# A change to a kernel

A Trainium2 kernel in raw Bass. Each change is traced through the code before it is run; then its result is given, and at the end why.

## The inputs

From the reference program:

~~~python
kernel_name = 'mk_gps_d1_gnn_r16_641b1f'
~~~

The reference program's inputs, by name, type and shape:

~~~text
x: float32 [3125, 256]
src: int32 [50000]
dst: int32 [50000]
L0_gnn_w1: float32 [256, 256]
L0_gnn_b1: float32 [256]
L0_gnn_w2: float32 [256, 256]
L0_gnn_b2: float32 [256]
L0_mix_Wqkv: float32 [768, 256]
L0_mix_bqkv: float32 [768]
L0_mix_Wproj: float32 [256, 256]
L0_mix_bproj: float32 [256]
L0_mix_temperature: float32 [1, 8, 1, 1]
L0_ffn_gate_w: float32 [256, 16]
L0_ffn_gate_b: float32 [16]
L0_ffn_w1: float32 [16, 256, 512]
L0_ffn_b1: float32 [16, 512]
L0_ffn_w2: float32 [16, 512, 256]
L0_ffn_b2: float32 [16, 256]
L0_ffn_gamma: float32 [256]
L0_ffn_beta: float32 [256]
~~~

## The kernel

This version passes the check below. Parts that the changes do not touch are left out, as marked.

~~~python
import numpy as np
import concourse.bass as bass
from concourse import mybir
from contextlib import ExitStack
F32 = mybir.dt.float32
F16 = mybir.dt.float16
BF16 = mybir.dt.bfloat16
I32 = mybir.dt.int32
I16 = mybir.dt.int16
U32 = mybir.dt.uint32
ALU = mybir.AluOpType
ACT = mybir.ActivationFunctionType
AX = mybir.AxisListType
N, D, E = 3125, 256, 50000
P, T = 125, 25
G = 5
EC = E // P
SLOT = 128
EARLY = 160
# ... lines 20 to 25 stand in the diff
GB = 8
NBATCH = NQ // GB
H, DH = 8, 32
CH = 2 * P
CHUNKS = T // 2 + 1
HALVES = 2 * CHUNKS
NX, FF = 16, 512
NT = 64
BEHIND = [[], [], [0, 1], [2, 3], [4]]
VECTOR_ADDS = (3, 4)
MAGIC = 12582912.0
MID = 1562
SCALE2 = float(DH) ** 0.5
LN_EPS = 1e-5
assert NQ * SLOT >= E + NB * (SLOT - 1) - SLOT + 1 and NT * SLOT > 2 * N + NX * (SLOT - 1) - SLOT
class Region:
    def __init__(self, tensor, start=0, end=None):
        self.tensor, self.at, self.end = tensor, start, end
    def take(self, shape, dt=F32, parts=128):
        size = int(np.prod(shape))
        words = size if dt in (F32, I32, U32) else (size + 1) // 2
        view = self.tensor[0:parts, self.at:self.at + words]
        self.at += words
        assert self.end is None or self.at <= self.end, (self.at, self.end)
        if dt is not F32:
            view = view.bitcast(dt)
        if len(shape) == 2:
            view = view.rearrange("p (a b) -> p a b", a=shape[0])
        if len(shape) == 3:
            view = view.rearrange("p (a b c) -> p a b c", a=shape[0], b=shape[1])
        return view
class Chain:
    def __init__(self, eng, sem):
        self.eng, self.sem, self.base, self.n = eng, sem, 0, 0
    def add(self, ins):
        ins.then_inc(self.sem, 1)
        self.n += 1
    def wait(self):
        self.eng.wait_ge(self.sem, self.base + self.n)
# ... lines 65 to 70 left out
class Semaphores:
    def __init__(self, sem):
        self.x_in = sem("x_in")
        self.edges_in = sem("edges_in")
        self.gnn_in = sem("gnn_in")
        self.raw_in = sem("raw_in")
        self.proj_in = sem("proj_in")
        self.extra_in = sem("extra_in")
        self.bias_zero = sem("bias_zero")
        self.bias_in = sem("bias_in")
        self.gate_in = sem("gate_in")
        self.b1_in = sem("b1_in")
        self.w_in = sem("w_in")
        self.late_in = sem("late_in")
        self.consts = sem("consts")
        self.preps = sem("preps")
        self.wT_mm = sem("wT_mm")
        self.dve_chain = sem("dve_chain")
        self.pool_chain = sem("pool_chain")
        self.act_chain = sem("act_chain")
        self.apart = sem("apart")
        self.ln_stats = sem("ln_stats")
        self.rstd_sd = sem("rstd_sd")
        self.xn_ready = sem("xn_ready")
        self.xnT_mm = sem("xnT_mm")
        self.xnT_ready = sem("xnT_ready")
        self.l1_mm = sem("l1_mm")
        self.h_ready = sem("h_ready")
        self.m_mm = sem("m_mm")
        self.m_evac = sem("m_evac")
        self.bias_split = sem("bias_split")
        self.ones_ok = sem("ones_ok")
        self.qkv_mm = sem("qkv_mm")
        self.qkv_evac = sem("qkv_evac")
        self.xn_row_ok = sem("xn_row_ok")
        self.sq_ok = sem("sq_ok")
# ... lines 107 to 112 stand in the diff
        self.col_gap_ok = sem("col_gap_ok")
        self.col_val_ok = sem("col_val_ok")
        self.sort_key_ok = sem("sort_key_ok")
        self.col_mm = sem("col_mm")
        self.sorted_ok = sem("sorted_ok")
        self.hot_src_ok = sem("hot_src_ok")
        self.agg_mm = sem("agg_mm")
        self.agg_add = sem("agg_add")
        self.mix_const_ok = sem("mix_const_ok")
        self.kd_ok = sem("kd_ok")
        self.kd_ps_ok = sem("kd_ps_ok")
        self.pairs_too_ok = sem("pairs_too_ok")
        self.selT_mm = sem("selT_mm")
        self.selT_ok = sem("selT_ok")
        self.k_sq_ok = sem("k_sq_ok")
        self.k_row_ok = sem("k_row_ok")
        self.v_row_ok = sem("v_row_ok")
        self.diag_mm = sem("diag_mm")
        self.pairs_ok = sem("pairs_ok")
        self.head_mm = sem("head_mm")
        self.bias_ok = sem("bias_ok")
        self.kvT_ok = sem("kvT_ok")
        self.kvT_mm = sem("kvT_mm")
        self.kv_ok = sem("kv_ok")
        self.q_row_ok = sem("q_row_ok")
        self.q_high_ok = sem("q_high_ok")
        self.q_rest_ok = sem("q_rest_ok")
        self.q_mid_ok = sem("q_mid_ok")
        self.split_ok = sem("split_ok")
        self.q_partsT_mm = sem("q_partsT_mm")
        self.qT_ok = sem("qT_ok")
        self.qnT_mm = sem("qnT_mm")
        self.q_ld_ok = sem("q_ld_ok")
        self.gram_mm = sem("gram_mm")
        self.den_terms_ok = sem("den_terms_ok")
        self.den_mm = sem("den_mm")
# ... lines 149 to 195 left out
def program(nc, x, src, dst, gnn_w1, gnn_b1, gnn_w2, gnn_b2, Wqkv, bqkv, Wproj, bproj, temperature,
            gate_w, gate_b, ffn_w1, ffn_b1, ffn_w2, ffn_b2, gamma, beta, out):
    ctx = ExitStack()
    with ctx:
        def sb(name, words):
            return ctx.enter_context(nc.sbuf_tensor(name, [128, words], F32))
        def sem(name):
            return ctx.enter_context(nc.semaphore(name))
        x_buf = sb("x_buf", T * D)
        node_buf = sb("node_buf", T * D)
        big = sb("big", NX * 2048)
        mid = sb("mid", 4352)
        const = Region(sb("const", 3288), 0, 3288)
# ... lines 209 to 212 left out
        iota_q = const.take([NQ], F16)
        iota_r = const.take([128], F16)
        iota_x = const.take([NX])
        tri = const.take([P], parts=P)
        tri_in = const.take([NB], parts=NB)
        ones = const.take([P])
# ... lines 219 to 227 left out
        mv = const.take([T, 2], parts=P)
        rstd = const.take([T], parts=P)
# ... lines 230 to 243 left out
        nodeT = Region(const.tensor, edges_at, edges_at + 3 * NQ).take([2, 2, P])
        c = Region(const.tensor, edges_at, edges_at + 3 * NQ)
# ... lines 246 to 259 left out
        c.at = max(c.at, edges_at + 4 * P)
# ... lines 261 to 265 left out
        m = Region(mid, 0, 4352)
# ... lines 267 to 273 left out
        m = Region(mid, 4 * D, 10 * D)
# ... lines 275 to 277 left out
        m = Region(mid, 4 * D, 4352)
# ... lines 279 to 281 left out
        m = Region(mid, 0, 4352)
        hot_x = m.take([NX, 2 * T], parts=P)
        run_x = m.take([NX, 2 * T], parts=P)
        hot_qx = m.take([2 * T, NT], F16, parts=P)
        m = Region(node_buf, 0, T * D)
        hot_rx = m.take([2 * T, 128], F16, parts=P)
        val_qx = m.take([2 * T, 2, NT], F16, parts=P)
        m = Region(mid, 0, 4352)
        tok_rows = m.take([4, D])
        tokT = m.take([2, 2, 128])
        w1_turn = [m.take([2 * FF])]
        hidT = m.take([2, 4, 128])
        y_rows = m.take([2, D])
        m = Region(node_buf, 0, T * D)
        b2_x = m.take([NX, D])
        gamma_bc = m.take([D], parts=P)
        beta_bc = m.take([D], parts=P)
        w1_turn.append(m.take([2 * FF]))
        experts = big[:, :].rearrange("p (e n) -> p e n", e=NX)
        m = Region(big, 0, NX * 2048)
        pick0 = m.take([T, D], parts=P)
        pick1 = m.take([T, D], parts=P)
        own = m.take([T, D], parts=P)
        b = Region(big, 0, NX * 2048)
        qkv = b.take([T, 3 * D], parts=P)
        phase = b.at
        src_i = b.take([EC], I32, parts=P)
        dst_i = b.take([EC], I32, parts=P)
        loc_f = b.take([EC], parts=P)
        bkt_h = b.take([EC], F16, parts=P)
        pos = b.take([EC], parts=P)
        slot_q = b.take([EC], parts=P)
        slot_r = b.take([EC], parts=P)
        val_dst = b.take([EC], parts=P)
        pow_loc = b.take([EC], parts=P)
        cnt = b.take([NB], parts=P)
        n_tiles = b.take([NB], parts=P)
        incl = b.take([NB], parts=P)
        off = b.take([NB], parts=P)
# ... lines 321 to 330 stand in the diff
        col_gap = [b.take([128], F16, parts=P) for _ in range(2)]
        past_end = b.take([NQ], parts=NB)
        neg_slot_r = src_i.bitcast(F32)
        neg_val = dst_i.bitcast(F32)
        slot_bits, slot_low, slot_exp, slot_odd, slot_high = [big[:, sorting + NQ * k:sorting + NQ * (k + 1)].bitcast(I32)
                                                              for k in range(5)]
        slot_pair = big[:, sorting + NQ * 5:sorting + NQ * 6]
        b.at = sort_end = max(after, b.at)
        norm = b.take([T, 2 * H], parts=P)
        features = b.at
        xnT = b.take([G, 2, P])
        hT = b.take([2, P])
        m_rows = b.take([G, D], parts=P)
# ... lines 344 to 350 stand in the diff
        b = Region(big, phase, sort_end)
        msgs = [big[:, 3 * D * k + D:3 * D * k + 2 * D] for k in range(2 * GB)]
        hot_src = big[:, 0:2 * GB * 3 * D].rearrange("p (a k c) -> p a k c", a=2, k=GB)[:, :, :, 2 * D:2 * D + 128]
        kv = b.take([2, 4, 128])
        kv_lin = b.take([2, 128])
        kv_diag = b.take([2, 128])
        gram = b.take([2, 128])
        k_total = b.take([2])
        v_total = b.take([2])
        head_block = b.take([128])
        den_const = b.take([128], BF16, parts=1)
        den_ones = b.take([CH], BF16, parts=1)
        bucket_pack = b.take([NQ // 4], parts=1)
        bucket_words = b.take([NQ // 4], I32, parts=1)
        q_lin = b.take([2, CH])
        q_sq = b.take([2, CH])
        den_terms = b.take([2, CH])
        den_rcp = b.take([2, CH])
        assert b.at <= sort_end
        b = Region(big, features, NX * 2048)
        pairs = b.take([H, 512], parts=P)
        kd = b.take([2, H, 48], parts=P)
        k_v_rows = b.take([2, 2, 257], parts=P)
        k_sq = b.take([2, 128], parts=P)
        b.at = features
        q_pairs = b.take([2, 4, CH])
        q_row = b.take([2, D], parts=P)
        q_rest = b.take([2, D], parts=P)
        q_parts = b.take([2, H, 3 * DH], BF16, parts=P)
        qT = b.take([2, 4 * CH], BF16, parts=96)
        mixT = b.take([2, CH])
        kvT = big[:, features:features + 1024].rearrange("p (a n) -> p a n", a=2)
        bank = [ctx.enter_context(nc.psum_tensor(f"bank{i}", [128, 512], F32)) for i in range(8)]
        def bview(i, a, c, parts=128, at=0):
            return bank[i][0:parts, at:at + a * c].rearrange("p (a c) -> p a c", a=a)
        lin_ps = [bank[2][:, 0:257], bank[3][:, 0:257]]
        diag_ps = [bank[2][:, 257:385], bank[3][:, 257:385]]
        sort_ps = bank[1][:, 0:NQ]
        ranks = bank[1][0:P, 0:EC]
# ... lines 390 to 394 left out
        iota_ps = bank[7][:, 0:NQ // 2].bitcast(F16)
# ... lines 396 to 419 left out
        def at(t, tiles):
            return isinstance(t, int) and t in tiles
# ... lines 422 to 429 left out
        def _(sp):
# ... lines 431 to 442 left out
            sp.dma_start(src_i, src.rearrange("(p e) -> p e", e=EC)).then_inc(s.edges_in, 16)
            sp.dma_start(dst_i, dst.rearrange("(p e) -> p e", e=EC)).then_inc(s.edges_in, 16)
# ... lines 445 to 487 left out
                for lo, hi in ((0, 112), (112, P)):
                    sp.dma_start(tiled(out)[lo:hi, rows, :], pick0[lo:hi, rows, :]).then_inc(s.stored, 16)
            sp.wait_ge(s.stored, 32 * (T // G))
        @block.gpsimd
        def _(pool):
            chain = Chain(pool, s.pool_chain)
            def zero(ap):
                chain.add(pool.memset(ap, 0.0))
            zero(ident)
            zero(tri)
            zero(tri_in)
            zero(head_mask)
            pool.memset(ones, 1.0)
            pool.memset(eps_t, LN_EPS)
            chain.add(pool.memset(pair_w, 0.5 / N))
            pool.iota(iota_q, [[1, NQ]], base=0, channel_multiplier=0, allow_small_or_imprecise_dtypes=True)
            pool.iota(iota_r, [[1, 128]], base=0, channel_multiplier=0, allow_small_or_imprecise_dtypes=True)
            pool.iota(iota_x, [[1, NX]], base=0, channel_multiplier=0, allow_small_or_imprecise_dtypes=True)
            pool.iota(tok_val, [[1, T], [0, 2]], base=-MID, channel_multiplier=T, allow_small_or_imprecise_dtypes=True)
            pool.iota(tok_pick, [[0, T], [1, 2]], base=1, channel_multiplier=0, allow_small_or_imprecise_dtypes=True)
            chain.wait()
            pool.affine_select(out=ident, in_=ident, compare_op=ALU.not_equal, fill=1.0, base=0,
                               pattern=[[-1, 128]], channel_multiplier=1)
            pool.affine_select(out=tri, in_=tri, compare_op=ALU.is_ge, fill=1.0, base=0,
                               pattern=[[-1, P]], channel_multiplier=1)
            pool.affine_select(out=tri_in, in_=tri_in, compare_op=ALU.is_gt, fill=1.0, base=0,
                               pattern=[[-1, NB]], channel_multiplier=1)
            def alone(ins):
                chain.add(ins)
                chain.wait()
            alone(pool.memset(trash_pad, 0.0))
            for h in range(4):
                alone(pool.memset(head_mask[32 * h:32 * h + 32, h:h + 1], 1.0))
            alone(pool.memset(pair_w[96:128, 3:4], 0.25 / N))
            pool.tensor_copy(ident_h, ident).then_inc(s.consts, 1)
            alone(pool.memset(one_rows, 0.0))
# ... lines 524 to 530 stand in the diff
                for k in range(4):
                    v = selw[32 * k:32 * k + 32, :].rearrange("p (d i) -> p d i", i=32)
                    alone(pool.affine_select(out=v, in_=v, compare_op=ALU.not_equal, fill=1.0, base=base,
                                             pattern=[[step, 16], [-1, 32]], channel_multiplier=1))
            pool.tensor_copy(sel.rearrange("p a b -> p (a b)"), selw).then_inc(s.preps, 1)
            pool.wait_ge(s.extra_in, 16 * len(EXTRA))
            pool.tensor_tensor(bsum_bc, bsum_bc, bproj_bc, ALU.add).then_inc(s.preps, 1)
            pool.tensor_scalar(temp_t, temp_t, SCALE2, None, ALU.mult).then_inc(s.preps, 1)
            def halve(t):
                part = sq.rearrange("p (h d) -> p h d", h=2 * H)
                pool.wait_ge(s.sq_ok, t + 1)
                for w in (16, 8, 4, 2):
                    chain.add(pool.tensor_tensor(part[:, :, 0:w], part[:, :, 0:w], part[:, :, w:2 * w], ALU.add))
                    chain.wait()
                pool.tensor_tensor(norm[:, bass.ds(t, 1), :].rearrange("p a h -> p (a h)").unsqueeze(2),
                                   part[:, :, 0:1], part[:, :, 1:2], ALU.add).then_inc(s.norm_part, 1)
            def front(g):
                for j in range(G):
                    t = g * G + j
                    if not at(t, (0,)):
                        halve(t - 1)
            front(0)
            with pool.Fori(1, T // G) as g:
                chain.enter(g, 1, 4 * G)
                front(g)
            chain.leave(T // G - 1)
            halve(T - 1)
            for j in range(G):
                pool.wait_ge(m_out[j], 16 * (T // G))
            chain.add(pool.memset(k_v_rows[:, :, :, 256:257], 1.0))
            chain.wait()
            pool.memset(trash_pad, 0.0).then_inc(s.mix_const_ok, 1)
            pool.wait_ge(s.preps, 3)
            pool.wait_ge(s.norm_ok, 1)
            pool.wait_ge(s.qkv_mm, T)
            pool.tensor_copy(sel_f, sel).then_inc(s.mix_const_ok, 1)
            def k_features(t, turn):
# ... lines 568 to 575 left out
                pool.tensor_tensor(k[:, :, 0:DH], heads, by.broadcast_to([P, H, DH]), ALU.mult)
                pool.tensor_tensor(k[:, :, DH:48], heads[:, :, 0:16], by.broadcast_to([P, H, 16]), ALU.mult).then_inc(s.kd_ok, 1)
                pool.wait_ge(s.kd_ok, t + 1)
                for h in range(5):
                    if h % 4 == 0 and not at(t, (0,)):
                        pool.wait_ge(s.head_mm, t * 2 + h // 4 - 1)
                    pool.tensor_tensor(pairs[:, h, :].rearrange("p (d i) -> p d i", i=DH),
                                       k[:, h, 0:DH].unsqueeze(1).broadcast_to([P, 16, DH]),
# ... lines 584 to 588 left out
            pool.tensor_copy(head_block.rearrange("p (h e) -> p h e", h=4),
                             head_mask.unsqueeze(2).broadcast_to([128, 4, DH])).then_inc(s.mix_const_ok, 1)
# ... lines 591 to 603 left out
            pool.tensor_tensor(val_qx[:, :, 1, :], hot_qx, tok_pick.rearrange("p t k -> p (t k)").unsqueeze(2).broadcast_to([P, 2 * T, NT]),
# ... lines 605 to 626 left out
            pool.wait_ge(s.beta_ok, T)
            for t in range(T):
                pool.wait_ge(s.fin_norm, t + 1)
                pool.tensor_tensor(pick0[:, t, :], pick0[:, t, :], gamma_bc, ALU.mult).then_inc(s.fin_gamma, 1)
                if t % G not in VECTOR_ADDS:
                    pool.wait_ge(s.fin_gamma, t + 1)
                    pool.tensor_tensor(pick0[:, t, :], pick0[:, t, :], x_sb[:, t, :], ALU.add).then_inc(s.fin_ok, 1)
        @block.scalar
        def _(act):
            act.wait_ge(s.consts, 1)
            def root(lo, hi, n):
                act.wait_ge(s.ln_stats, n)
                act.activation(rstd[:, lo:hi], mv[:, lo:hi, 1], ACT.Sqrt, bias=eps_t).then_inc(s.rstd_sd, 1)
            root(0, G, 1)
            def evac_xnT(g, j):
                t = g * G + j
                act.wait_ge(s.xnT_mm, t + 1)
                act.activation(xnT[:, j, :, :], bview(0, 2, P), ACT.Copy).then_inc(s.xnT_ready, 1)
            def squares(t):
                act.wait_ge(s.qkv_evac, t + 1)
                if not at(t, (0,)):
                    act.wait_ge(s.norm_part, t)
                apart(act)
                act.activation(sq, qkv[:, bass.ds(t, 1), 0:2 * D].rearrange("p a c -> p (a c)"), ACT.Square).then_inc(s.sq_ok, 1)
            def norm_roots(lo, hi):
                act.wait_ge(s.norm_part, hi)
                act.activation(norm[:, lo:hi, 0:H], norm[:, lo:hi, 0:H], ACT.Sqrt, scale=SCALE2)
                act.activation(norm[:, lo:hi, H:2 * H], norm[:, lo:hi, H:2 * H], ACT.Sqrt).then_inc(s.norm_root, 1)
            def column_gap(n, buffer, i):
                if not at(i, range(RING)):
                    act.wait_ge(s.col_mm, i - (RING - 1))
                if not at(n, (0, 1)):
                    act.wait_ge(s.col_val_ok, n - 1)
                act.activation(col_gap[buffer], iota_r[0:P, :], ACT.Square,
                               bias=neg_slot_r[:, bass.ds(i, 1)]).then_inc(s.col_gap_ok, 1)
            def column_value(n, buffer, i, slot):
# ... lines 663 to 668 stand in the diff
                todo = [(tile * 5 + k, tile * 16 + FRONT_ACT[k]) for tile, k in todo]
                if todo and todo[0][0] == 0:
                    act.wait_ge(s.sort_key_ok, 1)
                for n, i in todo:
                    column_gap(n, n % 2, i)
                for n, i in todo:
                    column_value(n, n % 2, i, i % RING)
            def front(g, rows_follow):
                for j in range(G):
                    t = g * G + j
                    act.wait_ge(s.l1_mm, t + 1)
                    for k in range(2):
                        last = act.activation(hT[:, k, :], bview(2 + j % 2, 2, P)[:, k, :], ACT.Relu, bias=gnn_b1T[:, k:k + 1])
                    last.then_inc(s.h_ready, 1)
                    early(t, 1, 2)
                    if rows_follow:
                        act.activation(node[:, bass.ds(t + G, 1), :].rearrange("p a c -> p (a c)"),
                                       x_sb[:, bass.ds(t + G, 1), :].rearrange("p a c -> p (a c)"), ACT.Identity,
                                       scale=rstd[:, bass.ds(t + G, 1)], bias=shift[:, bass.ds(t + G, 1)]).then_inc(s.xn_row_ok, 1)
                    if j < G - 1:
                        evac_xnT(g, j + 1)
                    elif not at(g, (T // G - 1,)):
                        evac_xnT(g + 1, 0)
                    early(t, 3)
                    act.wait_ge(s.qkv_mm, t + 1)
                    for half in range(2):
                        last = act.activation(qkv[:, bass.ds(t, 1), 384 * half:384 * half + 384].rearrange("p a c -> p (a c)"),
                                              bank[5 + half][0:P, 0:384], ACT.Copy)
                    last.then_inc(s.qkv_evac, 1)
                    early(t, 4)
                    act.wait_ge(s.m_mm, t + 1)
                    if not at(g, (0,)):
                        act.wait_ge(m_out[j], g * 16)
                    act.activation(m_rows[:, j, :], bank[4][0:P, 0:D], ACT.Copy).then_inc(s.m_evac, 1)
# ... lines 703 to 709 stand in the diff
            evac_xnT(0, 0)
            for k in range(4):
                act.wait_ge(s.wT_mm, k + 1)
                got = bview(4 + k, 4, 128)
                if k < 3:
                    for i in range(2):
                        last = act.activation(wqkvT[:, :, (2 * k + i) * 128:(2 * k + i + 1) * 128],
                                              got[:, 2 * i:2 * i + 2, :], ACT.Copy)
                else:
                    for i in range(2):
                        last = act.activation(wprojT[:, :, i * 128:(i + 1) * 128], got[:, 2 * i:2 * i + 2, :], ACT.Copy)
                last.then_inc(s.act_chain, 1)
            act.wait_ge(s.gnn_in, 32)
            act.wait_ge(s.bias_in, 16 * len(SMALL))
            front(0, False)
            act.wait_ge(s.ln_stats, 3)
            for g in range(1, T // G):
                front(g, g < T // G - 1)
            squares(T - 1)
            norm_roots(T - G, T)
            act.wait_ge(s.mix_const_ok, 1)
            def k_rows(t, turn):
                act.wait_ge(s.kd_ok, t + 1)
                if not at(t, (0, 1)):
                    act.wait_ge(s.pairs_too_ok, t * 3 - 3)
                act.activation(kd_ps[turn], kd[:, turn, 5:8, :], ACT.Copy).then_inc(s.kd_ps_ok, 1)
                if not at(t, (0, 1)):
                    act.wait_ge(s.diag_mm, t - 1)
                act.activation(k_v_rows[:, turn, :, 0:128].rearrange("p g (h d) -> p g h d", h=4),
                               kd[:, turn, :, 0:DH].rearrange("p (g h) d -> p g h d", g=2), ACT.Copy).then_inc(s.k_row_ok, 1)
                if not at(t, (0, 1)):
                    act.wait_ge(s.head_mm, t * 2 - 2)
                act.activation(k_v_rows[:, turn, :, 128:256],
                               qkv[:, bass.ds(t, 1), 2 * D:3 * D].rearrange("p a (g c) -> p (a g) c", g=2),
                               ACT.Copy).then_inc(s.v_row_ok, 1)
# ... lines 745 to 764 left out
            act.activation(selT, bview(7, 4, 128), ACT.Copy).then_inc(s.selT_ok, 1)
            def q_high(u, j):
# ... lines 767 to 770 left out
                act.activation(q_parts[:, j, :, 0:DH], q_row[:, j, :].rearrange("p (h d) -> p h d", h=H),
                               ACT.Copy).then_inc(s.q_high_ok, 1)
            def q_mid(u, j):
                act.wait_ge(s.q_rest_ok, u * 2 + j + 1)
                act.activation(q_parts[:, j, :, DH:2 * DH], q_rest[:, j, :].rearrange("p (h d) -> p h d", h=H),
                               ACT.Copy).then_inc(s.q_mid_ok, 1)
            def q_columns(u, g, tiles):
# ... lines 778 to 781 left out
                act.activation(qT[:, g, 0:4 * P * tiles].rearrange("p (h j n) -> p h j n", h=4, j=tiles),
                               q_partsT_ps[:, :, 0:tiles, 0:P], ACT.Copy).then_inc(s.qT_ok, 1)
            def q_terms(u, g, tiles):
# ... lines 785 to 789 left out
                act.activation(q_lin[:, g, 0:P * tiles], bank[6][:, 0:P * tiles], ACT.Copy)
# ... lines 791 to 832 left out
            def xn2T_of(g, turn, j):
# ... lines 834 to 837 left out
                act.activation(xn2T[:, (turn + j) % 2, :, :], bview(3 + (turn + j) % 2, 2, P), ACT.Copy).then_inc(s.xn2T_ok, 1)
            def node_columns(t):
# ... lines 840 to 842 left out
                act.activation(nodeT[:, t % 2, :, :], bview(7, 2, P), ACT.Copy).then_inc(s.nodeT_ok, 1)
            def second_pass(g, turn):
# ... lines 845 to 859 left out
                act.activation(rstd[:, 0:G], mv[:, 0:G, 1], ACT.Sqrt, bias=eps_t).then_inc(s.ln2_root, 1)
# ... lines 861 to 865 left out
            act.activation(b1T, bank[7][:, 0:NX * 4], ACT.Copy).then_inc(s.act_route_ok, 1)
# ... lines 867 to 891 left out
            for g in range(T // G):
                act.wait_ge(s.fin_stats, g + 1)
                act.activation(rstd[:, g * G:g * G + G], mv[:, g * G:g * G + G, 1], ACT.Sqrt, bias=eps_t).then_inc(s.fin_root, 1)
                act.wait_ge(s.fin_shift, g + 1)
                for t in range(G * g, G * g + G):
                    act.activation(pick0[:, t, :], pick1[:, t, :], ACT.Identity, scale=rstd[:, t:t + 1],
                                   bias=fin_shift[:, t:t + 1]).then_inc(s.fin_norm, 1)
        @block.vector
        def _(dve):
            chain = Chain(dve, s.dve_chain)
            def step(ins):
                chain.add(ins)
                chain.wait()
            def moments(lo, hi):
# ... lines 906 to 910 left out
                for t in range(lo, hi):
                    last = dve.bn_aggr(mv[:, t, :], stats[:, t, :])
                last.then_inc(s.ln_stats, 1)
            def inverse(lo, hi, n):
                dve.wait_ge(s.rstd_sd, n)
                step(dve.reciprocal(rstd[:, lo:hi], rstd[:, lo:hi]))
            def normalise(lo, hi):
                for t in range(lo, hi):
                    dve.tensor_scalar(node[:, t, :], x_sb[:, t, :], mv[:, t, 0:1], rstd[:, t:t + 1],
                                      ALU.subtract, ALU.mult).then_inc(s.xn_ready, 1)
            def split_bias():
                dve.wait_ge(s.bias_in, 16 * len(SMALL))
                rows = bias_bc[0:96, :]
                step(dve.tensor_copy(bias_parts, rows))
                step(dve.tensor_tensor(rows, rows, bias_parts, ALU.subtract))
                dve.tensor_copy(bias_parts[32:64, :], rows[32:64, :])
                step(dve.tensor_copy(bias_parts[64:96, :], rows[64:96, :]))
                step(dve.tensor_tensor(rows[64:96, :], rows[64:96, :], bias_parts[64:96, :], ALU.subtract))
                dve.tensor_copy(bias_parts[64:96, :], rows[64:96, :]).then_inc(s.bias_split, 1)
            def encode():
                high, rest, even, frac = slot_q, slot_r, pos, val_dst
                dve.tensor_scalar(pow_loc.bitcast(I32), loc_f, 2.0 ** 24, 2.0 ** 23, ALU.mult, ALU.add)
                step(dve.tensor_scalar(high, dst_i, 2048.0, 2048.0, ALU.is_ge, ALU.mult))
                step(dve.tensor_tensor(rest, dst_i, high, ALU.subtract))
                chain.add(dve.tensor_scalar(high, high, -2.0 / 2048.0, 1.0, ALU.mult, ALU.add))
                step(dve.tensor_scalar(even, rest, 1024.0, None, ALU.is_ge))
                chain.add(dve.tensor_tensor(pow_loc, pow_loc, high, ALU.mult))
                step(dve.scalar_tensor_tensor(frac, even, -1024.0, rest, ALU.mult, ALU.add))
                step(dve.tensor_scalar(frac, frac, 1.0 / 1024.0, 1.0, ALU.mult, ALU.add))
                step(dve.scalar_tensor_tensor(val_dst, even, 1.0, frac, ALU.add, ALU.mult))
                step(dve.tensor_scalar(neg_val, val_dst, -1.0, None, ALU.mult))
            dve.memset(bias_bc[0:96, :], 0.0).then_inc(s.bias_zero, 1)
            moments(0, G)
            inverse(0, G, 1)
            normalise(0, 2)
            split_bias()
            normalise(2, G)
            dve.wait_ge(s.edges_in, 32)
            step(dve.tensor_scalar(loc_f, src_i, 0.5, 1.0 / T, ALU.add, ALU.mult))
            step(dve.tensor_scalar(loc_f, loc_f, -0.5, MAGIC, ALU.add, ALU.add))
# ... lines 951 to 968 stand in the diff
            half = (SLOT - 1) / 2.0
            for dst_, src_ in ((n_tiles, total), (n_col, col)):
                chain.add(dve.tensor_scalar(dst_, src_, half, 1.0 / SLOT, ALU.add, ALU.mult))
            chain.wait()
            for dst_ in (n_tiles, n_col):
                chain.add(dve.tensor_scalar(dst_, dst_, MAGIC, None, ALU.add))
            chain.wait()
            chain.add(dve.tensor_scalar(n_tiles, n_tiles, MAGIC, None, ALU.subtract))
            dve.tensor_scalar(n_col, n_col, MAGIC, None, ALU.subtract).then_inc(s.sort_rows_ok, 1)
            chain.wait()
            step(dve.tensor_tensor_scan(incl, ones[0:P, 0:NB], n_tiles, 0.0, ALU.mult, ALU.add))
            step(dve.tensor_tensor(incl, incl, n_tiles, ALU.subtract))
            step(dve.scalar_tensor_tensor(off, incl, float(SLOT), before, ALU.mult, ALU.add))
            chain.add(dve.tensor_copy(bank[7][:, 0:NQ // 2], iota_q.bitcast(F32)))
# ... lines 983 to 994 stand in the diff
            step(dve.scalar_tensor_tensor(slot_r, slot_q, -float(SLOT), pos, ALU.mult, ALU.add))
            dve.tensor_scalar(neg_slot_r, slot_r, -1.0, None, ALU.mult).then_inc(s.sort_key_ok, 1)
            def columns(first, place, count, per, on_act):
                for c in range(count):
                    hot_q, hot_d = col_hot[(place + c) % RING]
                    col = lambda a: a[:, bass.ds(first + c, 1)]
                    if not (isinstance(first, int) and first + c < RING):
                        dve.wait_ge(s.col_mm, first + c - (RING - 1))
                    if (place + c) % per not in on_act:
                        dve.tensor_scalar(hot_d, iota_ps[0:P, 0:128], col(slot_r), col(val_dst), ALU.is_equal, ALU.mult)
                    dve.tensor_scalar(hot_q, iota_ps[0:P, :], col(slot_q), col(pow_loc), ALU.is_equal,
                                      ALU.mult).then_inc(s.col_hot_ok, 1)
            def norms(lo, hi, n):
                dve.wait_ge(s.norm_root, n)
                part = norm[:, lo:hi, :]
                step(dve.tensor_scalar(part, part, 1e-12, None, ALU.max))
                step(dve.reciprocal(part, part))
                dve.tensor_tensor(part[:, :, 0:H], part[:, :, 0:H], temp_t.unsqueeze(1).broadcast_to([P, hi - lo, H]), ALU.mult)
                dve.tensor_scalar(part[:, :, H:2 * H], part[:, :, H:2 * H], SCALE2 ** 0.5, None, ALU.mult).then_inc(s.norm_ok, 1)
            columns(0, 0, EARLY - 16, 16, FRONT_ACT)
            norms(0, T - G, 1)
            columns(EARLY - 16, EARLY - 16, 16, 16, FRONT_ACT)
            dve.wait_ge(s.sort_mm, 2)
            step(dve.tensor_copy(ends, bank[5][0:NB, 0:1]))
            dve.tensor_scalar(past_end, iota_q[0:NB, :], ends, None, ALU.is_ge).then_inc(s.sort_rows_ok, 1)
            dve.wait_ge(s.sort_mm, 3)
            dve.tensor_scalar(edge_bucket, bank[5][0:1, 0:NQ], float(NB - 1), None, ALU.min).then_inc(s.sort_rows_ok, 1)
            dve.wait_ge(s.sort_rows_ok, 4)
            norms(T - G, T, 2)
            def pair_product(t, turn, j):
                dve.wait_ge(s.kd_ps_ok, t + 1)
                if not at(t, (0,)):
                    dve.wait_ge(s.head_mm, t * 2)
                dve.tensor_tensor(pairs[:, 5 + j, :].rearrange("p (d i) -> p d i", i=DH),
                                  kd[:, turn, 5 + j, 0:DH].unsqueeze(1).broadcast_to([P, 16, DH]),
                                  windows(kd_ps[turn][:, j, 1:DH + 1], 16, 1), ALU.mult).then_inc(s.pairs_too_ok, 1)
            def sorted_list():
                dve.wait_ge(s.col_mm, EC)
# ... lines 1033 to 1049 left out
            def hot_batch(n, turn):
                dve.tensor_tensor(hot_src[:, turn, :, :], iota_r.unsqueeze(1).broadcast_to([128, GB, 128]),
                                  edge_loc[:, bass.ds(n * GB, GB)].unsqueeze(2).broadcast_to([128, GB, 128]),
                                  ALU.is_equal).then_inc(s.hot_src_ok, 1)
            def buckets(word):
# ... lines 1055 to 1057 left out
                return [nc.s_assert_within((w // 32 ** k) % 32, 0, NB - 1, skip_runtime_bounds_check_because="clamped to the last bucket when packed")
# ... lines 1059 to 1076 left out
            mask = head_mask.unsqueeze(2).broadcast_to([128, 4, DH])
# ... lines 1078 to 1089 left out
            for g in range(2):
                dve.wait_ge(s.kvT_mm, g + 1)
                dve.scalar_tensor_tensor(kv[:, g, :, :], bview(4 * g, 4, 128), 1.0, pair_w.unsqueeze(2).broadcast_to([128, 4, 128]),
                                         ALU.mult, ALU.mult).then_inc(s.kv_ok, 1)
            def q_rows(u, j):
                if not at(u, (0,)):
                    dve.wait_ge(s.qnT_mm, u * 2)
                dve.tensor_tensor(
                    q_row[:, j, :].rearrange("p (h d) -> p h d", h=H),
                    qkv[:, bass.ds(u * 2 + j, 1), 0:D].rearrange("p a (h d) -> p (a h) d", h=H),
                    norm[:, bass.ds(u * 2 + j, 1), 0:H].rearrange("p a h -> p (a h)").unsqueeze(2).broadcast_to([P, H, DH]),
# ... lines 1101 to 1125 left out
            def kv_diagonals():
                for g in range(2):
# ... lines 1128 to 1130 left out
                    chain.wait()
                    dve.tensor_tensor(by_head(kv_diag[:, g, :]), by_head(a_neg[:, g, :]), mask, ALU.mult)
            def add_bias(u, tiles):
                rows = x_sb[:, bass.ds(u * 2, tiles), :]
                dve.tensor_tensor(rows, rows, bsum_bc.unsqueeze(1).broadcast_to([P, tiles, D]), ALU.add).then_inc(s.bias_ok, 1)
# ... lines 1136 to 1192 left out
            chain.wait()
# ... lines 1194 to 1217 left out
            def choose(g):
                dve.wait_ge(s.gate_mm, g * G + G)
                dve.tensor_tensor(logits, bview(5, G, NX, P), gate_b_bc.unsqueeze(1).broadcast_to([P, G, NX]),
# ... lines 1221 to 1226 left out
                chain.wait()
# ... lines 1228 to 1231 left out
                chain.wait()
                dve.tensor_copy(score[:, bass.ds(g * G, G), :], top_val[:, :, 0:2])
                chain.add(dve.tensor_copy(choice[:, bass.ds(g * G, G), :], top_idx[:, :, 0:2]))
                chain.wait()
            def second_pass(g, turn):
# ... lines 1237 to 1248 left out
                chain.wait()
                apart(dve)
                for j in range(G):
                    last = dve.bn_aggr(mv[:, j, :], stats[:, j, :])
# ... lines 1253 to 1256 left out
                chain.add(dve.reciprocal(rstd[:, 0:G], rstd[:, 0:G]))
                chain.wait()
# ... lines 1259 to 1261 left out
                for j in range(G):
                    t = g * G + j
                    rows = x_sb[:, bass.ds(t, 1), :].rearrange("p a c -> p (a c)")
                    dve.tensor_scalar(xn2[:, turn, j, :], rows, mv[:, j, 0:1], rstd[:, j:j + 1], ALU.subtract,
# ... lines 1266 to 1283 left out
            step(dve.tensor_tensor(hot_x, iota_x[0:P, :].unsqueeze(2).broadcast_to([P, NX, 2 * T]),
                                   pick.unsqueeze(1).broadcast_to([P, NX, 2 * T]), ALU.is_equal))
            step(dve.tensor_tensor_scan(run_x.rearrange("p e c -> p (e c)"), ones[0:P, 0:1].broadcast_to([P, NX * 2 * T]),
# ... lines 1287 to 1295 left out
            chain.wait()
            for dst_ in (tiles_x, col_x):
                chain.add(dve.tensor_scalar(dst_, dst_, MAGIC, None, ALU.add))
            chain.wait()
            chain.add(dve.tensor_scalar(tiles_x, tiles_x, MAGIC, None, ALU.subtract))
            dve.tensor_scalar(col_x, col_x, MAGIC, None, ALU.subtract).then_inc(s.route_rows_ok, 1)
            chain.wait()
            step(dve.tensor_tensor_scan(incl_x, ones[0:P, 0:NX], tiles_x, 0.0, ALU.mult, ALU.add))
            step(dve.tensor_tensor(incl_x, incl_x, tiles_x, ALU.subtract))
            step(dve.scalar_tensor_tensor(off_x, incl_x, float(SLOT), bank[7][0:P, 64:64 + NX], ALU.mult, ALU.add))
            step(dve.scalar_tensor_tensor(off_x, off_x, -1.0, last_slot, ALU.add, ALU.subtract))
            step(dve.tensor_tensor(run_x, run_x, off_x.unsqueeze(2).broadcast_to([P, NX, 2 * T]), ALU.add))
# ... lines 1308 to 1312 left out
            step(dve.scalar_tensor_tensor(slot_rx, slot_qx, -float(SLOT), pos_x, ALU.mult, ALU.add))
            wide = lambda v, n: v.unsqueeze(2).broadcast_to([P, 2 * T, n])
            dve.tensor_tensor(hot_qx, iota_q[0:P, 0:NT].unsqueeze(1).broadcast_to([P, 2 * T, NT]), wide(slot_qx, NT),
                              ALU.is_equal).then_inc(s.route_rows_ok, 1)
            dve.wait_ge(s.route_rows_ok, 4)
            dve.tensor_tensor(val_qx[:, :, 0, :], hot_qx, wide(tok_val.rearrange("p t k -> p (t k)"), NT), ALU.mult)
            for c in range(0, 2 * T, 2 * G):
                dve.tensor_tensor(hot_rx[:, c:c + 2 * G, :], iota_r[0:P, :].unsqueeze(1).broadcast_to([P, 2 * G, 128]),
                                  slot_rx[:, c:c + 2 * G].unsqueeze(2).broadcast_to([P, 2 * G, 128]),
                                  ALU.is_equal).then_inc(s.tok_hot_ok, 1)
# ... lines 1323 to 1330 left out
            chain.add(dve.tensor_scalar(tok_expert, bank[6][0:1, 64:64 + NT], float(NX - 1), None, ALU.min))
            dve.wait_ge(s.route_mm, 3)
            ids, picks = bank[5][:, 0:NT], bank[5][:, NT:2 * NT]
            dve.tensor_scalar(tok_gather, ids, float(MID), None, ALU.add)
            dve.wait_ge(s.pool_route_ok, 1)
            step(dve.scalar_tensor_tensor(unused, picks, 0.0, trash.rearrange("p a b -> p (a b)"), ALU.is_equal, ALU.mult))
            step(dve.scalar_tensor_tensor(out_row, picks, float(N), unused, ALU.mult, ALU.add))
            dve.scalar_tensor_tensor(tok_scatter, ids, float(MID - N), out_row, ALU.add, ALU.add).then_inc(s.tok_ok, 1)
# ... lines 1339 to 1376 left out
            def shift_of(g):
                dve.wait_ge(s.fin_root, g + 1)
                tiles = slice(G * g, G * g + G)
                step(dve.reciprocal(rstd[:, tiles], rstd[:, tiles]))
                dve.scalar_tensor_tensor(fin_shift[:, tiles], mv[:, tiles, 0], -1.0, rstd[:, tiles], ALU.mult,
# ... lines 1382 to 1387 left out
            for g in range(T // G):
# ... lines 1389 to 1399 left out
                for t in tiles:
                    last = dve.bn_aggr(mv[:, t, :], stats[:, t, :])
# ... lines 1402 to 1410 left out
        def _(pe):
# ... lines 1412 to 1425 left out
            def columns(first, place, count, values):
                for c in range(count):
# ... lines 1428 to 1431 left out
                    group = dict(start=at(first, (0,)) and c == 0, stop=at(first, (EC - count,)) and c == count - 1)
# ... lines 1433 to 1486 left out
            mm(bank[7][0:P, 0:NB], tri, cnt, start=True, stop=True)
            mm(bank[7][0:P, 64:64 + NB], ones[0:P, :], cnt, start=True, stop=True)
            mm(bank[7][0:NB, 128:129], cnt, ones[0:P, 0:1], start=True, stop=True).then_inc(s.sort_mm, 1)
# ... lines 1490 to 1495 left out
            mm(bank[5][0:NB, 0:1], tri_in, n_col, start=True, stop=True).then_inc(s.sort_mm, 1)
# ... lines 1497 to 1529 left out
            mm(bank[5][0:1, 0:NQ], ones[0:NB, 0:1], past_end, start=True, stop=True).then_inc(s.sort_mm, 1)
# ... lines 1531 to 1745 left out
            mm(bank[7][0:P, 128:128 + NX], ones[0:P, :], count_x, start=True, stop=True)
            mm(bank[7][0:NX, 192:193], count_x, ones[0:P, 0:1], start=True, stop=True).then_inc(s.route_mm, 1)
# ... lines 1748 to 1757 left out
            mm(bank[6][0:1, 64:64 + NT], ones[0:NX, 0:1], past_x, start=True, stop=True).then_inc(s.route_mm, 1)
# ... lines 1759 to 1820 left out
~~~

## The check

Each version is built for the chip and then run in the instruction-level simulator with its race detector on. The run must end, and the outputs must be finite and agree with the reference within bounds. A version can fail by a data race, a semaphore race, a deadlock, NaN or inf, wrong values, a read of memory that it has not written, or a refusal by the build. The simulator fills memory that was never written with NaN and refuses most reads of bytes that still belong to an earlier tile.

## Change 1, to the kernel above

~~~diff
--- before.py
+++ after.py
@@ -20,6 +20,7 @@
 PER = 10
 RING = 10
 FRONT_ACT = (2, 5, 8, 11, 14)
+COUNT_TILES = (2, 3, 4)
 KEY_ACT = (1, 3, 5, 7, 9)
 NB = T
 NQ = 416
@@ -107,6 +108,8 @@
         self.norm_part = sem("norm_part")
         self.norm_root = sem("norm_root")
         self.norm_ok = sem("norm_ok")
+        self.bucket_hot_ok = sem("bucket_hot_ok")
+        self.bucket_cnt_ok = sem("bucket_cnt_ok")
         self.sort_rows_ok = sem("sort_rows_ok")
         self.sort_mm = sem("sort_mm")
         self.col_hot_ok = sem("col_hot_ok")
@@ -321,10 +324,12 @@
         n_col = b.take([1], parts=NB)
         ends = b.take([1], parts=NB)
         shift = b.take([T], parts=P)
+        late_qkv = Region(big, (T - 7) * 3 * D, T * 3 * D)
+        bucket_hot = late_qkv.take([NB, EC], F16, parts=P)
         sorting = b.at
-        wave_hot = b.take([G, EC], F16, parts=P)
-        wave_at = b.at
-        wave_pos = b.take([G, EC], parts=P)
+        count_out = b.take([G, EC], F16, parts=P)
+        selw_at = b.at
+        selw = b.take([512])
         after = b.at
         b.at = sorting
         col_hot = [(b.take([NQ], BF16, parts=P), b.take([128], F16, parts=P)) for _ in range(RING)]
@@ -344,7 +349,6 @@
         bias_parts = b.take([4 * D], BF16, parts=96)
         one_rows = b.take([128], BF16, parts=96)
         raw_w = b.take([8, D])
-        wave_pos_flat = big[:, wave_at:wave_at + 512]
         bproj_bc = b.take([D], parts=P)
         raw_flat = raw_w.rearrange("p a b -> p (a b)")
         sq = raw_flat[0:P, 0:512]
@@ -524,7 +528,6 @@
             for k in range(3):
                 pool.memset(one_rows[32 * k:32 * k + 1, :], 1.0).then_inc(s.ones_ok, 1)
                 pool.wait_ge(s.ones_ok, k + 1)
-            selw = wave_pos_flat
             chain.add(pool.memset(selw, 0.0))
             chain.wait()
             for base, step in ((0, 0), (-1, -1), (31, -1)):
@@ -663,6 +666,12 @@
                 act.wait_ge(s.col_gap_ok, n + 1)
                 act.activation(col_hot[slot][1], col_gap[buffer], ACT.Relu, scale=neg_val[:, bass.ds(i, 1)],
                                bias=val_dst[:, bass.ds(i, 1)]).then_inc(s.col_val_ok, 1)
+            def counts(k):
+                for n in range(G):
+                    act.wait_ge(s.bucket_hot_ok, k * G + n + 1)
+                    last = act.activation(count_out[:, n, :], bucket_hot[:, k * G + n, :], ACT.Copy,
+                                          accum_out=cnt[:, k * G + n:k * G + n + 1])
+                last.then_inc(s.bucket_cnt_ok, 1)
             def early(t, *picks):
                 first = T - EARLY // 16
                 todo = [(t + (k == 5) - first, k % 5) for k in picks if first <= t + (k == 5) < T]
@@ -703,7 +712,9 @@
                     early(t, 5)
                     if not at(t, (0,)):
                         squares(t - 1)
-                    if at(t, (3,)):
+                    if t in COUNT_TILES:
+                        counts(COUNT_TILES.index(t))
+                    if at(t, (4,)):
                         root(G, T, 2)
                     if at(t, (T - 3,)):
                         norm_roots(0, T - G)
@@ -951,18 +962,19 @@
             step(dve.tensor_scalar(loc_f, loc_f, MAGIC, None, ALU.subtract))
             step(dve.scalar_tensor_tensor(bkt_h, loc_f, -float(T), src_i, ALU.mult, ALU.add))
             encode()
+            counted = G * len(COUNT_TILES)
+            for n in range(counted):
+                dve.tensor_scalar(bucket_hot[:, n, :], bkt_h, float(n), None, ALU.is_equal).then_inc(s.bucket_hot_ok, 1)
+            for n in range(counted, NB):
+                last = dve.tensor_scalar(bucket_hot[:, n, :], bkt_h, float(n), 0.0, ALU.is_equal, ALU.add,
+                                         accum_out=cnt[:, n:n + 1])
+            chain.add(last)
             moments(G, T)
-            for w in range(NB // G):
-                for j in range(G):
-                    last = dve.tensor_scalar(wave_hot[:, j, :], bkt_h, float(w * G + j), 0.0, ALU.is_equal, ALU.add,
-                                             accum_out=cnt[:, w * G + j:w * G + j + 1])
-                chain.add(last)
-                chain.wait()
-                if w == 0:
-                    inverse(G, T, 2)
-                    dve.scalar_tensor_tensor(shift[:, G:T], mv[:, G:T, 0], -1.0, rstd[:, G:T], ALU.mult,
-                                             ALU.mult).then_inc(s.ln_stats, 1)
-                    normalise(G, 2 * G)
+            inverse(G, T, 2)
+            dve.scalar_tensor_tensor(shift[:, G:T], mv[:, G:T, 0], -1.0, rstd[:, G:T], ALU.mult,
+                                     ALU.mult).then_inc(s.ln_stats, 1)
+            normalise(G, 2 * G)
+            dve.wait_ge(s.bucket_cnt_ok, len(COUNT_TILES))
             dve.memset(pos, 0.0).then_inc(s.sort_rows_ok, 1)
             dve.wait_ge(s.sort_mm, 1)
             before, total, col = bank[7][0:P, 0:NB], bank[7][0:P, 64:64 + NB], bank[7][0:NB, 128:129]
@@ -983,12 +995,9 @@
             step(dve.tensor_scalar(off, off, -1.0, None, ALU.add))
             for w in range(NB // G):
                 for j in range(G):
-                    last = dve.tensor_scalar(wave_hot[:, j, :], bkt_h, float(w * G + j), None, ALU.is_equal)
-                step(last)
-                for j in range(G):
-                    step(dve.tensor_tensor_scan(ranks, ones[0:P, 0:1].broadcast_to([P, EC]), wave_hot[:, j, :],
+                    step(dve.tensor_tensor_scan(ranks, ones[0:P, 0:1].broadcast_to([P, EC]), bucket_hot[:, w * G + j, :],
                                                 off[:, w * G + j:w * G + j + 1], ALU.mult, ALU.add))
-                    step(dve.copy_predicated(pos, wave_hot[:, j, :].bitcast(I16), ranks))
+                    step(dve.copy_predicated(pos, bucket_hot[:, w * G + j, :].bitcast(I16), ranks))
             step(dve.tensor_scalar(slot_q, pos, -half, 1.0 / SLOT, ALU.add, ALU.mult))
             step(dve.tensor_scalar(slot_q, slot_q, MAGIC, None, ALU.add))
             step(dve.tensor_scalar(slot_q, slot_q, MAGIC, None, ALU.subtract))
~~~

### Trace

1. Hunks in diff order:
- `COUNT_TILES = (2, 3, 4)` is added.
- Semaphores `bucket_hot_ok` and `bucket_cnt_ok` are added.
- `bucket_hot` [25, 400] F16 goes into `late_qkv`, over the last seven tiles of `qkv`. `wave_hot` and `wave_pos` give way to `count_out` [5, 400] F16 and `selw` [512].
- `wave_pos_flat` and the `selw = wave_pos_flat` line go.
- ScalarE gains `counts(k)`: five Copy activations with `accum_out` into `cnt`.
- In `front`, `counts` is called at t = 2, 3, 4, and `root(G, T, 2)` moves from t = 3 to t = 4.
- VectorE writes all 25 one-hots, counts buckets 15 to 24 itself, then runs moments, inverse, shift, normalise, and a wait on `bucket_cnt_ok`.
- The rank scans read `bucket_hot`.

2. Does `bucket_hot` fit? `late_qkv` runs from 18 * 768 = 13824 to 19200 words. 25 * 400 halves are 5000 words, ending at 18824. The assertion in `take` holds.

3. Does the sorting area still hold? EC = 400, so `count_out` is 1000 words and `selw` 512, making `after` = sorting + 1512 (formerly + 3000). The second layout is 10 * (208 + 64) + 2 * 64 + 416 = 3264 words, so `sort_end` is that maximum in both versions. `selw` starts at sorting + 1000, exactly the old `wave_at`; its address is unchanged, and it is disjoint from `count_out`.

4. Can ScalarE overwrite `bucket_hot` with `qkv` rows before the scans read it? The first overlapping tile is t = 18. At t = 14, `early(t, 5)` has `first` = 15 and t + 1 = 15, so it gives tile 0, k = 0, and `act.wait_ge(s.sort_key_ok, 1)`. VectorE raises `sort_key_ok` after the last scan and `copy_predicated`. ScalarE therefore writes tiles 18 to 24 later. That wait closes the question.

5. Who writes `cnt`, and is it complete for the PE? Columns 0 to 14 come from `counts(0..2)`; 15 to 24 from VectorE. In `counts(k)` the waits are k * 5 + n + 1: 1..5, 6..10, 11..15, and `bucket_hot_ok` receives exactly 15 increments, in bucket order. VectorE waits `bucket_cnt_ok` >= 3 before `dve.memset(pos, 0.0).then_inc(s.sort_rows_ok, 1)`. Its own columns are covered by `chain.add(last)` and the `chain.wait()` inside `step(dve.reciprocal(...))` of `inverse`. The PE's wait is in a left-out line, but that increment is a sound signal for all 25 columns.

6. Are the new operands legal? The Trainium skill (ScalarE activation tables) gives ACTIVATE an accumulator output that sums fp32 results along the free dimension. The output is F16 in SBUF and `cnt` is fp32 in SBUF. Ones and zeros are exact in F16, and counts up to 400 are exact in fp32.

7. Is `count_out` reused safely? `counts(1)` rewrites the bytes of `counts(0)` on the same engine. Between them ScalarE raises `h_ready` for t = 3 and waits `m_mm` >= 4, the matmul whose name and place follow that hidden row; the Trainium skill (PSUM page) calls the ScalarE queue strict FIFO. The PE lines are left out. The values in `count_out` are never read, so no wrong value could come from it. The first VectorE write of `col_hot` over it follows the `bucket_cnt_ok` wait.

8. Does `counts` itself block? At t = 2 ScalarE waits for bucket 4's one-hot. VectorE reaches it after `normalise(2, G)`, the `edges_in` wait and `encode()`. The earlier ScalarE-related wait is `inverse(0, G, 1)`, met by `root(0, G, 1)` before `front`. All 15 increments precede `moments(G, T)` and any second wait on ScalarE. So `counts` at 2, 3 and 4 does not close a cycle.

9. Does moving `root(G, T, 2)` to t = 4 close one? VectorE's order is now: `moments(G, T)` raises `ln_stats` to 2, then `inverse(G, T, 2)` executes `dve.wait_ge(s.rstd_sd, 2)`. Only after it come `shift` and `normalise(G, 2 * G)`, which write `node` tiles 5 to 9 and raise `xn_ready` to 6..10. `rstd_sd` has 1 from `root(0, G, 1)`; the second increment is `root(G, T, 2)`.

ScalarE in `front(0, False)`:
- j = 0..3: after the Relu, `evac_xnT(0, j + 1)` needs `xnT_mm` >= j + 2, at most 5. Tiles 0 to 4 are normalised already, so these pass.
- t = 3: formerly `root(G, T, 2)` ran at the end of this tile. Now only `counts(1)` runs there.
- t = 4, j = 4: `j < G - 1` is false and g = 0 is not the last group, so `evac_xnT(g + 1, 0)` runs. Inside it, t = 5 and `act.wait_ge(s.xnT_mm, t + 1)` asks for 6.
- Only after this call come the qkv and m evacuations, `squares(3)`, `counts(2)` and then `if at(t, (4,)): root(G, T, 2)`.

10. Can `xnT_mm` reach 6 without that root? The sixth transpose is of tile 5. Tile 5 of `node` is written by `normalise(G, 2 * G)` alone: ScalarE's row writes are under `rows_follow`, which is False in group 0, and begin with tile t + G = 10 in group 1. The PE's waiting line is left out, but the count 6 that `evac_xnT` uses for tile 5 stands for tile 5 transposed, which needs those rows; a PE without that wait would read unwritten rows in the version that passes.

11. The ring is therefore: ScalarE at t = 4 waits `xnT_mm` >= 6; the PE waits for tile 5's `xn_ready`; VectorE waits `rstd_sd` >= 2 before producing it; `rstd_sd` 2 comes from ScalarE's `root` later in the same tile. GpSimd has no increment of any of these three. No schedule of the in-order queues escapes it. With the root at t = 3 it stood before the wait for 6, so the ring was open.

12. Later places: the scans read `bucket_hot[:, w * G + j, :]` for 0..24, all written by VectorE, and the F16 bitcast to I16 keeps 400 elements. They lie past the stalled wait and are never reached.

13. Weighing: space, aliasing, counts and operands close on the printed lines; `count_out` reuse leaves only a slight doubt. The cycle of step 11 is certain and is met in the first group of tiles. The forecast is a hang with ScalarE stuck on `xnT_mm` >= 6 and VectorE on `rstd_sd` >= 2.

Verdict before the run: it deadlocks (chance of passing: 3 in 100).

### Result

The version deadlocked.

~~~text
DeadlockException: Deadlock detected!
simulate(): machine quiescent with 26 timeline(s) still parked — deadlock:
  core 0 I-12657: parked on SemWait { wait: SyncWait { sync_type: semaphore, id: 127, ant_name: Some("m_evac"), wait_mode: sem_ge_reg, wait_value: None, wait_reg: Some("SP_tmp_119") }, receive_overhead_ns: 0 }
  core 0 I-3079: parked on SemWait { wait: SyncWait { sync_type: semaphore, id: 122, ant_name: Some("xnT_mm"), wait_mode: sem_ge_imm, wait_value: Some(6), wait_reg: None }, receive_overhead_ns: 8 }
  core 0 I-368: parked on SemWait { wait: SyncWait { sync_type: semaphore, id: 133, ant_name: Some("sq_ok"), wait_mode: sem_ge_imm, wait_value: Some(4), wait_reg: None }, receive_overhead_ns: 35 }
[cut]
~~~

## Trying a fix

Steps 9 and 11 found this: I-3079 parks on `xnT_mm` >= 6, ScalarE's `evac_xnT(1, 0)`. I-368 is GpSimd's `halve(3)` awaiting `sq_ok` 4 from the `squares(3)` behind it. The moved root must again precede that call; the counts can stay.

~~~diff
--- before.py
+++ after.py
@@ -715,5 +715,5 @@
                     if t in COUNT_TILES:
                         counts(COUNT_TILES.index(t))
-                    if at(t, (4,)):
+                    if at(t, (3,)):
                         root(G, T, 2)
                     if at(t, (T - 3,)):
~~~

At t = 3 the root needs only `ln_stats` 2, raised by `moments(G, T)` after all one-hots. VectorE then supplies tile 5 before its wait on `bucket_cnt_ok` 3, so `evac_xnT(1, 0)` can pass and `counts(2)` follows. No count or space changes. The remaining risk is a fault hidden by the hang: the accumulator's start value or the reuse of `count_out`, whose ordering rests on left-out PE lines. That risk looks small. Chance of passing: 87 in 100.

The patched version passed the check.

The run confirms that restoring the root to t = 3 cures the deadlock, and that no second fault shows in the check; the patched version was not run on a chip. Only the moved line is given up: the counts on ScalarE and the kept one-hots stay. The root still follows `counts(1)` and, through `ln_stats` 2, VectorE's ten own counts.

## Why change 1 failed

The rule comes from the code: an engine must not wait for a result that depends on its own later increment. The kernel before the change had the root at the end of t = 3, ahead of the look-ahead `evac_xnT(g + 1, 0)`, and that order alone protected these lines. That the PE waits for tile 5's rows is inferred from the printed counts, since its lines are left out.

A chip would hang as well: the Trainium skill calls the ScalarE and VectorE queues strict FIFO.

The trace in hindsight. The forecast of a deadlock was right, and steps 9 to 11 decided it. The printed messages show ScalarE's wait on `xnT_mm` >= 6; VectorE's wait on `rstd_sd` >= 2 is not among the printed lines and follows from the code. Steps 10 and 11 rested on left-out PE lines for the wait on tile 5's rows, and step 5 on the PE's unseen wait for `sort_rows_ok`. Step 7's small doubt about rewriting `count_out` carries over to the patched version, which keeps those lines and passed; that settles it for the checker only. The same pass supports, for the checker, steps 2 to 6 on space, the overlap with `qkv`, the counts and the accumulator output.

To carry over. When an increment moves later in an in-order engine's loop, list every wait that engine now meets before it, including an evacuation that looks ahead into the next group, and trace whether any of them depends on that increment.
